# A change to a kernel

A Trainium2 kernel in Tile. Each change is traced through the code before it is run; then its result is given, and at the end why.

## The inputs

From the reference program:

~~~python
kernel_name = 'mk_adaln_attn_ffn_d1_seqx_r4_3b4c06'
~~~

The reference program's inputs, by name, type and shape:

~~~text
x: float32 [32, 64, 1024]
itok_B_0_2: int32 [32]
itok_B_0_7: int32 [32]
L0_cond_W: float32 [1024, 1024]
L0_cond_lora_A: float32 [5, 1024, 32]
L0_cond_lora_B_w: float32 [1024, 32]
L0_attn_w_qkv: float32 [1536, 1024]
L0_attn_b_qkv: float32 [1536]
L0_attn_w_o: float32 [1024, 1024]
L0_attn_b_o: float32 [1024]
L0_cond2_W: float32 [1024, 1024]
L0_cond2_Wr: float32 [8, 1024]
L0_cond2_A: float32 [8, 16, 1024]
L0_cond2_B: float32 [8, 1024, 16]
L0_ffn_W_base: float32 [1024, 1024]
L0_ffn_b_base: float32 [1024]
L0_ffn_W_router: float32 [8, 1024]
L0_ffn_A: float32 [8, 16, 1024]
L0_ffn_B: float32 [8, 1024, 16]
~~~

## The kernel

This version passes the check below. Parts that the changes do not touch are left out, as marked.

~~~python
import math
from contextlib import ExitStack
from functools import partial
import numpy as np
import concourse.bacc as bacc
import concourse.bass as bass
import concourse.tile as tile
from concourse import mybir
from concourse._compat import with_exitstack
from concourse.bass_utils import run_bass_kernel_spmd
F32 = mybir.dt.float32
I32 = mybir.dt.int32
AF = mybir.ActivationFunctionType
ALU = mybir.AluOpType
AX = mybir.AxisListType
P = 128
D = 1024
KC = D // P
B, S = 32, 64
T = B * S
HD, NH, NKV = 32, 32, 8
E, R = 8, 16
NL, LR = 5, 32
TH = T // 2
BH = TH // S
NT = TH // P
NS = TH // 512
BS = 512 // S
HB = S // 2
WG = 256
NQ = D + 2 * NKV * HD
NF = D + E * R + E
SCALE = 1.0 / math.sqrt(HD)
_C = {}
# ... lines 35 to 48 left out
NCONST = _n
# ... lines 50 to 64 left out
def block_kernel(ctx: ExitStack, tc: tile.TileContext, a, out: bass.AP):
    nc = tc.nc
    PSUM = bass.MemoryType.PSUM
    const = ctx.enter_context(tc.tile_pool(name="const", bufs=1))
    xp = ctx.enter_context(tc.tile_pool(name="xp", bufs=1))
    wp = ctx.enter_context(tc.tile_pool(name="wp", bufs=2))
    scratch = ctx.enter_context(tc.tile_pool(name="scratch", bufs=1, space=bass.MemoryType.DRAM))
    tp = ctx.enter_context(tc.tile_pool(name="tp", bufs=11))
    sm = ctx.enter_context(tc.tile_pool(name="sm", bufs=4))
    psum = ctx.enter_context(tc.tile_pool(name="psum", bufs=5, space=PSUM))
    def ps_tile(name):
        return psum.tile([P, 512], F32, tag="ps", name=name)
    def group_bank(name):
        return psum.tile([P, 512], F32, tag="bank", name=name, bufs=3)
    def tmp(name):
        return tp.tile([P, 512], F32, tag="t", name=name)
    def small(name):
        return sm.tile([P, NT, E], F32, tag="small", name=name, bufs=12)
    late = {}
    cst = const.tile([P, NCONST], F32, tag="consts", name="consts")
# ... lines 85 to 90 left out
    index = const.tile([P, B + B // 2], I32, tag="index", name="index")
    def load_x(hf):
        t = [xp.tile([P, TH], F32, tag=f"x{kc}", name=f"x{kc}_{hf}") for kc in range(KC)]
        for kc in range(KC):
            nc.sync.dma_start(t[kc], a["xT"][kc, :, hf * TH : (hf + 1) * TH])
        return t
# ... lines 97 to 109 left out
    rows_of = const.tile([P, B], I32, tag="rows_of", name="rows_of")
    lang = const.tile([P, B // 2], F32, tag="lang", name="lang")
    lbias = const.tile([P, B // 2, E], F32, tag="lbias", name="lbias")
# ... lines 113 to 128 left out
    H = KC // 2
    def by_sequence(m):
        return m.rearrange("p (b t) -> p b t", t=S)
    def weight_sums(w, name, s=None, which=range(4)):
# ... lines 133 to 135 left out
        if s is None:
            s = wp.tile([P, 4, h, P], F32, tag="s", name=f"s_{name}")
# ... lines 138 to 147 left out
    def column_sums(t, b, cols, which=range(4)):
        t1, t2, t3, t4 = (None if x is None else cols(x) for x in t)
        for j in which:
            if j == 0:
                nc.vector.tensor_sub(t1, b(0, 1), b(0, 0))
            elif j == 1:
                nc.vector.tensor_sub(t2, b(1, 1), t1)
            elif j == 2:
                nc.vector.tensor_sub(t3, b(1, 1), b(0, 1))
            else:
                nc.vector.tensor_sub(t4, b(1, 0), t2)
    class Columns:
        def __init__(self, b, n, h, tiles):
            self.b, self.n, self.h, self.tiles = b, n, h, tiles
        def make(self, kc, which=range(4)):
            whole = len(self.b(kc, 0).shape) == 2
            column_sums(
                [t and t[kc] for t in self.tiles],
                lambda i, c: self.b(i * self.h + kc, c),
                lambda t: t[:, : self.n] if whole else by_sequence(t),
                which,
            )
        def __call__(self, j, kc):
            return self.tiles[j][kc][:, : self.n]
    def columns(name, pool, b, n, h=H):
        tiles = [pool.tile([P, h, 512], F32, tag=f"sum{j}", name=f"sum{j}_{name}") for j in range(4)]
        c = Columns(b, n, h, [[t[:, kc, :] for kc in range(h)] for t in tiles])
        c.whole = tiles
        return c
    def all_column_sums(name, pool, b, n):
        t = columns(name, pool, b, n)
        t.pool = pool
        for j in range(3):
            for kc in range(H):
                t.make(kc, (j,))
        return t
    class Group:
        def __init__(self, name, w, s, t, out, extra=None, known=None, bank=group_bank, late=False):
            self.name, self.out, self.extra, self.known, self.late = name, out, extra, known, late
            self.n, self.b, self.new = t.n, t.b, bank
            self.h = t.h
            if s is None:
                self.weights = w
            else:
                self.whole(w, s)
            self.t = t
        def whole(self, w, s):
            h = self.h
            self.weights = {"11": w[:, :h, :P], "12": w[:, h:, :P], "22": w[:, h:, P:]}
            for j in range(4):
                self.weights[f"s{j + 1}"] = s[:, j]
        def right(self, x, kc):
            if x[0] == "t":
                return self.t(int(x[1]) - 1, kc)
            return self.b((int(x[0]) - 1) * self.h + kc, int(x[1]) - 1)
        def bank(self, x):
            return self.new(f"{self.name}_{x}")[:, : self.n]
        def sum(self, x):
            return tmp(f"{self.name}_{x}")[:, : self.n]
        def mult(self, ps, left, right, first=False, kcs=None):
            for kc in range(self.h) if kcs is None else kcs:
                self.last = nc.tensor.matmul(
                    ps,
                    self.weights[left][:, kc, :],
                    self.right(right, kc),
                    start=first and kc == 0,
                    stop=kc == self.h - 1,
                    skip_group_check=True,
                )
        def more(self, ps, r, c):
            if self.extra is not None:
                for lhs, rhs in self.extra(r, c):
                    nc.tensor.matmul(ps, lhs, rhs, start=False, stop=True, skip_group_check=True)
        def tell(self, r, c, add):
            if self.known is not None:
                self.known(r, c, add)
        def p1(self):
            self.x, self.add10 = self.bank("x"), self.sum("p1")
            self.mult(self.x, "11", "11", True)
            nc.scalar.copy(self.add10, self.x)
            self.tell(1, 0, self.add10)
        def p6(self):
            self.y, self.add01 = self.bank("y"), self.sum("u1")
            self.mult(self.y, "s2", "t2", True)
            nc.vector.tensor_add(self.add01, self.y, self.add10)
            self.tell(0, 1, self.add01)
        def p5(self):
            self.z = self.bank("z")
            self.mult(self.z, "s1", "t1", True)
            if not self.late:
                self.more(self.z, 1, 1)
        def p7(self):
            self.mult(self.y, "s3", "t3")
            self.add11 = self.sum("u2")
            nc.vector.tensor_add(self.add11, self.y, self.add10)
            self.tell(1, 1, self.add11)
        def out11(self):
            self.out(1, 1, self.z, self.add11)
        def p2(self):
            self.mult(self.x, "12", "21")
            if not self.late:
                self.out00()
        def out00(self):
            self.more(self.x, 0, 0)
            self.out(0, 0, self.x, None)
        def p3(self):
            self.mult(self.z, "s4", "22")
            self.more(self.z, 0, 1)
            self.out(0, 1, self.z, self.add01)
        def p4(self):
            self.mult(self.y, "22", "t4")
            if not self.late:
                self.out10()
        def out10(self):
            self.more(self.y, 1, 0)
            self.out(1, 0, self.y, self.add10)
        MAIN = ("p1", "p6", "p5", "p7", "out11", "p2", "p3", "p4")
        EARLY = ("p1", "p2", "p6", "p5", "p7", "out11", "p4", "p3")
        def main(self):
            for step in self.MAIN:
                getattr(self, step)()
        def early(self):
            for step in self.EARLY:
                getattr(self, step)()
    class Quarter(Group):
        def sum(self, x):
            if x != "u1":
                self.pair = tmp(f"{self.name}_{x}")
            at = self.n if x == "u1" else 0
            return self.pair[:, at : at + self.n]
        def begin(self):
            self.p1()
            self.p6()
        def middle(self, last=False, behind=None):
            if last:
                self.p7()
            self.p5()
            if behind is not None:
                behind()
            self.p2()
            if not last:
                self.p7()
            self.out11()
        def end(self):
            self.p4()
            self.p3()
    SEVEN = (
        *(("p1", "11", "11"), ("p6", "s2", "t2"), ("p2", "12", "21"), ("p7", "s3", "t3")),
        *(("p5", "s1", "t1"), ("p3", "s4", "22"), ("p4", "22", "t4")),
    )
    PRIOR = {"p6": "a", "p2": "a", "p7": "b", "p3": "b", "p4": "c"}
    KEPT = {"p1": "a", "p6": "b", "p7": "c", "p5": "z"}
    OUT = {"p2": (0, 0), "p3": (0, 1), "p4": (1, 0), "p5": (1, 1)}
    class RankGroup(Group):
        def __init__(self, name, w, s, t, out, rank, z_bank=group_bank):
            super().__init__(name, w, s, t, out, late=True)
            self.rank, self.z_bank = rank, z_bank
        def rows(self, ps, r, c, at):
            lhs, rhs = self.rank(r, c, slice(at * LR, (at + 1) * LR))
            nc.tensor.matmul(ps, lhs, rhs, start=False, stop=True, skip_group_check=True)
        def p5(self):
            self.z = self.z_bank(f"{self.name}_z")[:, : self.n]
            self.mult(self.z, "s1", "t1", True)
        def part(self, x, kcs):
            if x == "p5":
                if 0 in kcs:
                    self.z = self.z_bank(f"{self.name}_z")[:, : self.n]
                self.mult(self.z, "s1", "t1", True, kcs)
            else:
                self.mult(self.z, "s4", "22", kcs=kcs)
        def last_rows(self):
            self.rows(self.z, 0, 1, 3)
        def out01(self):
            self.out(0, 1, self.z, self.add01)
        def together(self, held=None):
            for at, (ps, r, c) in enumerate(((self.x, 0, 0), (self.y, 1, 0), (self.z, 1, 1))):
                self.rows(ps, r, c, at)
            if held is not None:
                held.last_rows()
            self.out11()
            self.out(0, 0, self.x, None)
            if held is not None:
                held.out01()
        def some(self, *what, held=None):
            for at, (r, c) in enumerate(what):
                self.rows(self.z if c == 1 else self.y if r == 1 else self.x, r, c, at)
            if held is not None:
                held.last_rows()
        def p4(self):
            self.mult(self.y, "22", "t4")
            self.out(1, 0, self.y, self.add10)
        def p3(self):
            self.mult(self.z, "s4", "22")
        def main(self, begun=0, held=None):
            steps = (
                *(self.p1, self.p6, self.p5, self.p7, self.p2),
                *(lambda: self.together(held), self.p4, self.p3),
            )
            for step in steps[begun:]:
                step()
    def load_w(from_, name):
        w = wp.tile([P, KC, WG], F32, tag="w", name=f"w_{name}")
        nc.sync.dma_start(w, from_)
        return w
    hp = ctx.enter_context(tc.tile_pool(name="hp", bufs=2))
    def gather(to, at):
        nc.gpsimd.indirect_dma_start(
            to, None, a["a1"], bass.IndirectOffsetOnAxis(ap=rows_of[:, at : at + 1], axis=0)
        )
    def gathered(s, new, n):
        tiles = []
        for b0 in range(0, BS, n):
            t = new(f"a1_0_{s}_{b0}")
            for b in range(n):
                gather(t[:, b, :], s * BS + b0 + b)
            tiles.append(t)
        return tiles
# ... lines 365 to 382 left out
        def stacked():
            ps = ps_tile(f"low_{hf}_{s}")
            nc.tensor.matmul(ps, stack, rows, start=True, stop=True)
            nc.scalar.copy(low[:, s * 512 : (s + 1) * 512], ps)
        return lambda: half(0), lambda: half(1), stacked
    def new_low(hf):
        return hp.tile([P, TH], F32, tag="hw", name=f"low_{hf}")
    later = []
    def done_later():
        while later:
            later.pop(0)()
    cqkv = scratch.tile([P, KC, NQ], F32, tag="cqkv", name="cqkv")
    cffn = scratch.tile([P, KC, NF], F32, tag="cffn", name="cffn")
    cf7 = scratch.tile([P, 7, 8, 2, 2, P], F32, tag="cf7", name="cf7")
    sqk = scratch.tile([P, 6, 4, H, P], F32, tag="sqk", name="sqk")
    FACTORS = ("s1", "s2", "11", "21", "12", "22", "s3", "s4")
    b1q = const.tile([P, NQ], F32, tag="b1q", name="b1q")
    b1d = const.tile([P, 6, P], F32, tag="b1d", name="b1d")
    b2s = scratch.tile([P, NF], F32, tag="b2s", name="b2s")
    wos = scratch.tile([P, 8, 4, 2, P], F32, tag="wos", name="wos")
    def differences(dst, src, n):
        v = src[:, : n * 2 * P].rearrange("p (g r o) -> p g r o", r=2, o=P)
        nc.gpsimd.tensor_sub(dst, v[:, :, 0, :], v[:, :, 1, :])
    with tc.tile_pool(name="gen", bufs=1) as gen:
        def low_rows(name, low, right, n, dst, rows=None):
            for at in range(0, n, 512):
                m = min(512, n - at)
                ps = ps_tile(f"{name}_{at}")
                for kc in range(KC):
                    nc.tensor.matmul(
                        ps[:, :m], low[:, kc, :], right[:, kc, at : at + m],
                        start=kc == 0, stop=kc == KC - 1,
                    )
                rows = tmp(f"{name}o_{at}") if rows is None else rows
                nc.scalar.copy(rows[:, :m], ps[:, :m])
                nc.scalar.dma_start(dst[:, at : at + m], rows[:, :m])
        def rank_rows(name, low, right, n, dst):
            banks = {at: ps_tile(f"{name}_{at}") for at in range(0, n, 512)}
            def stacked(at, rows):
                ps = ps_tile(f"{name}s_{at}")
                nc.tensor.matmul(ps, stack, rows, start=True, stop=True)
                nc.scalar.copy(dst[:, at : at + 512], ps)
            def half(i):
                for at, ps in banks.items():
                    for g in range(4):
                        kc = i * H + g
                        nc.tensor.matmul(
                            ps[g * LR : (g + 1) * LR], low[:, kc, :], right[:, kc, at : at + 512],
                            start=i == 0, stop=i == 1,
                        )
                    if i == 1:
                        rows = tmp(f"{name}o_{at}")
                        nc.scalar.copy(rows, ps)
                        later.append(lambda at=at, rows=rows: stacked(at, rows))
            return lambda: half(0), lambda: half(1)
        def halves(right, n):
            return lambda kc, c: right[:, kc, c * n // 2 : (c + 1) * n // 2]
        def sums_of(name, right, n):
            t = Columns(halves(right, n), n // 2, H, [None] * 4)
            def make(*which):
                for j in which:
                    s = gen.tile([P, H, 512], F32, tag=f"sum{j}", name=f"sum{j}_{name}")
                    t.tiles[j] = [s[:, kc, :] for kc in range(H)]
                    for kc in range(H):
                        t.make(kc, (j,))
            return t, make
# ... lines 449 to 451 left out
        ):
            h = n // 2
            ws, groups, sums = list(first), {}, {}
            which = (0, 1, 2, 3) if kept is None else (0, 2, 1, 3)
            def load(g):
                while len(ws) <= min(g, 3):
                    ws.append(load_w(a[inner][which[len(ws)]], f"{name}{len(ws)}"))
            def out(g, r, c, ps, add):
                o = tmp(f"{name}{g}{r}{c}")[:, :h] if kept is None else kept(g, r, c)
                if add is None:
                    nc.scalar.copy(o, ps)
                else:
                    nc.vector.tensor_add(o, ps, add)
                if diagonal and r == c:
                    d = o[:, which[g] * P : (which[g] + 1) * P]
                    nc.vector.tensor_add(d, d, ident)
                if kept is None:
                    nc.scalar.dma_start(dst[:, g + r * H, at + c * h : at + (c + 1) * h], o)
            done = list(order) if order is not None else [(0, step) for step in Group.EARLY]
            done += [(g, step) for g in range(done[-1][0] + 1, 4) for step in Group.MAIN]
            for g, step in done:
# ... lines 473 to 475 left out
                elif g not in sums and step not in parts.get(g, {}).get("steps", ()):
                    load(g + 1)
                    sums[g] = weight_sums(ws[g], f"{name}{g}")
                    if g in groups:
                        groups[g].whole(ws[g], sums[g])
                        groups[g].new = group_bank
                    else:
                        groups[g] = Group(f"{name}{g}", ws[g], sums[g], t, partial(out, g))
                getattr(groups[g], step)()
                if (g, step) in after:
                    after[g, step](ws[g] if g < len(ws) else None)
        wq = gen.tile([P, KC, D], F32, tag="right", name="wq")
        wkv = gen.tile([P, KC, NQ - D], F32, tag="wkv", name="wkv")
        w3 = gen.tile([P, KC, D], F32, tag="right", name="w3")
        w3x = gen.tile([P, KC, NF - D], F32, tag="w3x", name="w3x")
        b1 = gen.tile([P, KC, LR], F32, tag="b1", name="b1")
        w0, w1 = (wp.tile([P, KC, WG], F32, tag="w", name=f"w_cq{g}") for g in range(2))
# ... lines 493 to 496 left out
        for g in range(4):
            ahead[g] = {"steps": ("p1", "p2")}
            for left_of, ks in (("11", first_half), ("12", second_half)):
                if g < 2:
# ... lines 501 to 504 left out
        def load(to, from_):
            queue = queues.pop(0) if queues else nc.sync
            queue.dma_start(to, from_)
        def load_ahead(g, left_of, ks, part=slice(0, H)):
            ks = slice(ks.start + part.start, ks.start + part.stop)
            load(ahead[g][left_of][:, part], a["w1"][g, :, ks, outs[0]])
        def load_right(kcs, cols):
            for kc in range(kcs.start, kcs.stop):
                load(wq[:, kc, cols], a["wqkv"][:, kc, cols])
# ... lines 514 to 540 left out
        def gather_first(s):
            tags = iter(("w_os", "s_os"))
            first_pass[s] = gathered(
                s, lambda name: gen.tile([P, 4, KC * LR], F32, tag=next(tags), name=name), 4
            )
        def load_first(w):
            for half in b1q_rows:
                half()
            first_pass["x"], first_pass["low"] = load_x(0), new_low(0)
        def first_ranks(s):
            *halves_of_ranks, stacked = ranks(0, s, first_pass["x"], first_pass[s], first_pass["low"])
            for step in halves_of_ranks:
                step()
            later.append(stacked)
            if s == 0:
                gather_first(1)
        def after_first_sum(w):
            done_later()
            for kc in range(H):
                t_cq.make(kc, (3,))
            labels_and_languages()
            gather_first(0)
        def load_kv(w):
            nc.sync.dma_start(wkv, a["wqkv"][:, :, D:])
            done_later()
        multiply(
            "cq", "w1", t_cq, D, cqkv, 0, first=(w0, w1), parts=ahead,
            order=[
                *((g, step) for step in ("p1", "p2") for g in range(4)),
                (0, "p6"),
                *(
                    (at, step)
                    for g in range(4)
                    for at, step in (
                        *((g, "p5"), (g, "p7"), *([(g + 1, "p6")] if g < 3 else [])),
                        *((g, "out11"), (g, "p4"), (g, "p3")),
                    )
                ),
            ],
            after={
                (3, "p2"): load_first,
                (0, "p6"): after_first_sum,
                (1, "p3"): load_kv,
                (2, "p6"): lambda w: first_ranks(0),
                (2, "p5"): lambda w: done_later(),
                (3, "p7"): lambda w: first_ranks(1),
                (3, "out11"): lambda w: make_ckv(0, 1, 2),
                (3, "p4"): lambda w: done_later(),
            },
        )
# ... lines 591 to 593 left out
        def load_w3(w):
            nc.sync.dma_start(w3, a["w3"][:, :, :D])
            nc.sync.dma_start(w3x, a["w3"][:, :, D:])
        multiply(
            "ckv", "w1", t_ckv, NQ - D, cqkv, D,
            after={
                (0, "p1"): lambda w: b1kv_rows[1](),
                (0, "p7"): lambda w: done_later(),
                (1, "p4"): load_w3,
                (3, "out11"): lambda w: make_cf(0),
            },
# ... lines 605 to 607 left out
        b2 = hp.tile([P, TH], F32, tag="hw", name="b2").rearrange("p (k o) -> p k o", o=P)
        nc.sync.dma_start(b2, a["b2"])
        def narrow(g, w):
            for r in range(2):
                ps = ps_tile(f"cx{g}{r}")
                for kc in range(KC):
                    nc.tensor.matmul(
                        ps[:, : NF - D], w[:, kc, r * P : (r + 1) * P], w3x[:, kc, :],
                        start=kc == 0, stop=kc == KC - 1,
                    )
                o = tmp(f"cx{g}{r}")[:, : NF - D]
                nc.scalar.copy(o, ps[:, : NF - D])
                nc.scalar.dma_start(cffn[:, (0, 2, 1, 3)[g] + r * H, D:], o)
        def wo_sums(*ns):
            for n in ns:
                wo = gen.tile([P, H, WG], F32, tag="w_os", name=f"w_os{n}")
                nc.sync.dma_start(wo, a["wo"][n % 4, :, n // 4 * H : (n // 4 + 1) * H, :])
                s = gen.tile([P, 4, 2, P], F32, tag="s_os", name=f"s_os{n}")
                weight_sums(wo, None, s)
                nc.gpsimd.dma_start(wos[:, n], s)
        cf = gen.tile([P, 2, 2, 2, 512], F32, tag="wkv", name="cf")
        at_of = {left: n for n, (_, left, _) in enumerate(SEVEN)}
        def block_of(left):
            r, k = int(left[0]) - 1, int(left[1]) - 1
            return [cf[:, i, k, r, :] for i in range(2)]
        sums_of_cf = {}
        def level_one(kappa, j, x, y, op):
            s = [tmp(f"cfs{kappa}{j}{i}") for i in range(2)]
            for i in range(2):
                op(s[i], x[i], y[i])
            sums_of_cf[j] = s
        def level_two(kappa, left, x):
            def pairs(v):
                return v.rearrange("p (s o) -> p s o", s=2)
            a11, a21, a12, a22 = (pairs(v)[:, i] for v in x for i in range(2))
            s, t = (tmp(f"cft{kappa}{left}{i}") for i in range(2))
            s1, s2, s3, s4 = (pairs(v)[:, i] for v in (s, t) for i in range(2))
            nc.vector.tensor_add(s1, a21, a22)
            nc.vector.tensor_sub(s2, s1, a11)
            nc.vector.tensor_sub(s3, a11, a21)
            nc.vector.tensor_sub(s4, a12, s2)
            for at, two in enumerate((s, *x, t)):
                nc.sync.dma_start(
                    cf7[:, at_of[left], 2 * at : 2 * at + 2, kappa].rearrange("p s q o -> p s (q o)"),
                    pairs(two),
                )
        def levels(kappa, step):
# ... lines 655 to 662 left out
            elif step == "p3":
# ... lines 664 to 666 left out
                two("s1", s[1])
            elif step == "p4":
                one(2, s[1], b11, v.tensor_sub)
                two("s2", s[2])
            elif step == "p6":
                one(4, b12, s[2], v.tensor_sub)
                two("s4", s[4])
            else:
                two("12", b12)
        def first_w(w):
            narrow(2, w)
            first_pass["w4"] = load_w(cqkv[:, :, 4 * WG : 5 * WG], "qk04")
        multiply(
            "cf", "w2", t_cf, D, None, 0, diagonal=True, kept=lambda g, r, c: cf[:, g % 2, r, c, :],
            after={
                (0, "p1"): lambda w: (narrow(0, w), wo_sums(0)),
                (0, "p7"): lambda w: (low_rows("b2x", b2, w3x, NF - D, b2s[:, D:]), wo_sums(1)),
                (0, "p3"): lambda w: wo_sums(2),
                (1, "p6"): lambda w: wo_sums(3),
                (1, "p7"): lambda w: wo_sums(4),
                (1, "out11"): lambda w: levels(0, "out11"),
                (1, "p2"): lambda w: levels(0, "p2"),
                (1, "p3"): lambda w: levels(0, "p3"),
                (1, "p4"): lambda w: narrow(1, w),
                (2, "p6"): lambda w: (levels(0, "p4"), wo_sums(5)),
                (2, "p7"): lambda w: wo_sums(6),
                (2, "out11"): lambda w: levels(0, "p6"),
                (2, "p3"): lambda w: (levels(0, "p7"), wo_sums(7)),
                (2, "p4"): first_w,
                (3, "out11"): lambda w: levels(1, "out11"),
                (3, "p2"): lambda w: levels(1, "p2"),
                (3, "p3"): lambda w: levels(1, "p3"),
                (3, "p4"): lambda w: ([levels(1, step) for step in ("p4", "p6", "p7")], narrow(3, w)),
            },
        )
        b2f_rows = gen.tile([P, 2, 512], F32, tag="w3x", name="b2f_rows")
# ... lines 703 to 706 left out
    late["logits"] = const.tile([P, KC, 32], F32, tag="wr", name="wr")
    nc.sync.dma_start(late["logits"], a["wr2"])
    in_order.close()
    def load_late():
        nc.sync.dma_start(late["logits"][:, :, E : 2 * E], cffn[:, :, NF - E :])
    def gates_of(n, hf, lgv, more):
        nm = f"r{n}_{hf}"
        def wide(v):
            return v.unsqueeze(2).to_broadcast([P, NT, E])
        def one(name):
            return sm.tile([P, NT], F32, tag="one", name=f"{name}{nm}", bufs=10)
# ... lines 718 to 720 left out
        def first_max(lv, k):
            m = one(f"m{k}")
            nc.vector.tensor_reduce(m, lv, AX.X, ALU.max)
            eq = small(f"eq{k}{nm}")
            nc.vector.tensor_tensor(eq, lv, wide(m), ALU.is_equal)
            nc.vector.tensor_mul(eq, eq, em)
            i = one(f"i{k}")
            nc.vector.tensor_reduce(i, eq, AX.X, ALU.min)
            oh = small(f"oh{k}{nm}")
            nc.vector.tensor_tensor(oh, em, wide(i), ALU.is_equal)
            return m, oh
# ... lines 732 to 746 left out
        gates = late["pool"].tile([P, NT, E, R], F32, tag="gates", name=f"gates{nm}")
        nc.gpsimd.tensor_copy(gates, oh1.unsqueeze(3).to_broadcast([P, NT, E, R]))
        return gates
    def gates_turned(n, hf, gates):
        nm, turned = f"r{n}_{hf}", []
        for s in range(NS):
            gp = ps_tile(f"gp{nm}_{s}")
# ... lines 754 to 760 left out
            nc.scalar.copy(gs, gp)
            turned.append(gs)
        return turned
    def scaled(n, hf, h, gs):
        nm = f"r{n}_{hf}"
        both = hp.tile([P, TH], F32, tag="hw", name=f"hw{nm}")
        hw = [both[:, s * 512 : (s + 1) * 512] for s in range(NS)]
        for s in range(NS):
            nc.vector.tensor_mul(hw[s], h[s], gs[s])
        return hw
    def scoped(name, bufs=1, side="left"):
        return pools.enter_context(tc.tile_pool(name=name, bufs=bufs, side=side, reuse_waits="tile"))
    def new_q(hf):
        return scoped(f"q{hf}").tile([P, 2, BH, 4, S], F32, tag="q", name=f"q_{hf}")
    for hf in range(2):
        x = first_pass["x"] if hf == 0 else load_x(hf)
        def x_half(kc, c, x=x):
            return x[kc].rearrange("p (b c t) -> p b c t", c=2, t=S)[:, :, c, :]
# ... lines 779 to 787 left out
        def in_place_of(j, name):
            return xt.pool.tile([P, 4, 512], F32, tag=f"sum{j - 1}", name=f"{name}_{hf}")
# ... lines 790 to 797 left out
        def low_half(c, low=low):
            return low.rearrange("p (b c t) -> p b c t", c=2, t=S)[:, :, c, :]
        k = act.tile([P, 2, BH, S], F32, tag="k", name=f"k_{hf}")
        v = act.tile([P, 4, 2, NKV * HD], F32, tag="v", name=f"v_{hf}")
        def rope(oc, s, raw):
            bs = slice(s, BH, 2)
            dst = q[:, oc // 4, bs, oc % 4, :] if oc < KC else k[:, oc - KC, bs, :]
            c3 = cos.unsqueeze(1).to_broadcast([P, BS, S])
            s3 = sin.unsqueeze(1).to_broadcast([P, BS, S])
            t2 = tmp(f"t2_{hf}_{oc}_{s}")
            rv, t2v = by_sequence(raw), by_sequence(t2)
            nc.vector.stream_shuffle(t2, raw, [i ^ 1 for i in range(32)])
            nc.vector.tensor_mul(dst, t2v, s3)
            nc.gpsimd.tensor_mul(t2v, rv, c3)
            rotated()
            unfinished.append((dst, dst, t2v))
        unfinished = []
        def rotated():
            while unfinished:
                nc.vector.tensor_add(*unfinished.pop())
        def qk_pair(g, z_bank=group_bank, sums=range(4)):
# ... lines 819 to 827 left out
                    def key_block(x, kb):
                        return None if x is None else x.rearrange("p (b k t) -> p k b t", k=2, t=HB)[:, kb]
# ... lines 830 to 840 left out
            def rank(r, c, rows):
                b = b1d[rows, g, :] if (r, c) == (0, 1) else b1q[rows, (2 * g + r) * P : (2 * g + r + 1) * P]
                return b, low_half(c)[rows]
# ... lines 844 to 847 left out
            else:
                s = wp.tile([P, 4, H, P], F32, tag="s", name=f"s_qk{hf}{g}")
# ... lines 850 to 854 left out
        def v_turned(c, banks=(group_bank, group_bank)):
            for i in range(2):
                ps = banks[i](f"v_{hf}_{c}_{i}")
                for n in range(4):
                    kb, r = n // 2, n % 2
                    at = (2 * kb + i) * P
                    nc.tensor.transpose(ps[:, n * P : (n + 1) * P], v_blocks[r, c][:, at : at + P], ident)
                nc.scalar.copy(v[:, 2 * c + i].rearrange("p k o -> p (k o)"), ps)
        def sequences(u):
            c, i = u % 4 // 2, u % 2
            return [8 * i + 2 * n + c for n in range(4)]
# ... lines 866 to 883 left out
        def rows_of_keys(v):
            v = v.rearrange("p (n k) -> p n k", k=3 * HB)
            return v[:, :, :HB], v[:, :, HB:]
        def wide(v, n):
            return v.unsqueeze(2).to_broadcast([P, 8, n])
        def masked(u, sc=None, pairs=range(2)):
            sc = sc or scores(u)
            for two in pairs:
                e = ep.tile([P, 1024], F32, tag="e", name=f"e_{hf}_{u}_{two}")[:, : 24 * HB]
                for i in range(2):
                    nc.vector.transpose(e[:, 12 * HB * i : 12 * HB * (i + 1)], sc[2 * two + i][:, : 12 * HB])
                diagonal = e.rearrange("p (n k t) -> p n k t", k=3, t=HB)[:, :, 0::2]
                upper = mask.unsqueeze(1).unsqueeze(1).to_broadcast([P, 8, 2, HB])
                nc.gpsimd.tensor_add(diagonal, diagonal, upper)
                units.setdefault(u, []).append(e)
        def maxima(u, pairs=range(2)):
            for two in pairs:
                top = sm.tile([P, 2, 8], F32, tag="top", name=f"top_{hf}_{u}_{two}", bufs=4)
                es = rows_of_keys(units[u][two])
                for i in range(2):
                    nc.vector.tensor_reduce(top[:, i], es[i], AX.X, ALU.max, negate=True)
                tops.setdefault(u, []).append(top)
                nc.gpsimd.tensor_add(es[0], es[0], wide(top[:, 0], HB))
        def exponentials(u, pairs=range(2)):
            for two in pairs:
                top = tops[u][two]
                tot = sm.tile([P, 2, 8], F32, tag="tot", name=f"tot_{hf}_{u}_{two}", bufs=4)
                es = rows_of_keys(units[u][two])
                for n in range(8):
                    nc.scalar.activation(
                        es[1][:, n], es[1][:, n], AF.Exp, bias=top[:, 1, n : n + 1], accum_out=tot[:, 1, n : n + 1]
                    )
                nc.scalar.activation(es[0], es[0], AF.Exp)
                tots.setdefault(u, []).append(tot)
        def normalised(u):
            if u not in tots:
                exponentials(u)
            tops.pop(u)
            for two, tot in enumerate(tots.pop(u)):
                es = rows_of_keys(units[u][two])
                nc.vector.tensor_reduce(tot[:, 0], es[0], AX.X, ALU.add)
                nc.vector.reciprocal(tot, tot)
                for i in range(2):
                    nc.gpsimd.tensor_mul(es[i], es[i], wide(tot[:, i], (i + 1) * HB))
        def turned(u, to):
            to = to.rearrange("p j k -> p (j k)")[:, : 48 * HB]
            for two, e in enumerate(units.pop(u)):
                nc.vector.transpose(to[:, two * 24 * HB : (two + 1) * 24 * HB], e)
            return to.rearrange("p (j m k) -> p j m k", j=4, m=4)
        def values(us, turned):
            g = us[0] // 4
            av = [ps_tile(f"av_{hf}_{us[0]}_{n}").rearrange("p (i k) -> p i k", i=2) for n in range(4)]
            for i, u in enumerate(us):
                for kb in range(2):
                    for j in range(4):
                        for n in range(4):
                            rows, head = slice(n * HB, (n + 1) * HB), 4 * g + j
                            to = av[n][j * HD : (j + 1) * HD, i].rearrange("p (m t) -> p m t", m=4)
                            nc.tensor.matmul(
                                to[:, :, kb * HB :],
                                v[rows, u % 4, kb, head * HD : (head + 1) * HD],
                                turned[i][rows, j, :, (0, S)[kb] : (S, 3 * HB)[kb]],
                                start=kb == 0,
                                stop=kb == 1,
                                skip_group_check=True,
                            )
            for n in range(4):
                b = sequences(us[0])[n]
                to = q[:, g, b : b + 8 * len(us) - 7 : 8].rearrange("p i m t -> p i (m t)")
                nc.scalar.copy(to, av[n][:, : len(us)])
        with tc.issue_after(late["sum"].ins) if hf == 1 else ExitStack():
            pair = qk_pair(4)
        if hf == 0:
            with tc.manual_schedule(engines={mybir.EngineType.PE}):
                for do in (pair.p1, pair.p6, pair.p5, pair.p7, pair.p2):
                    do()
                for kc in range(H):
                    xt.make(kc, (3,))
        else:
            with tc.manual_schedule(engines={mybir.EngineType.PE}):
                for do in first_halves:
                    do()
                pair.p1()
                for do in second_halves + (pair.p6,) + sums + (pair.p5, pair.p7):
                    do()
                for kc in range(H):
# ... lines 970 to 977 left out
        pair.out01()
        if hf == 0:
            load_late()
        def o_columns(G):
            return lambda kc, c: q[:, G, c::2, kc, :]
        def o_load(G, p):
            nm = f"o{hf}{G}{p}"
            w = wp.tile([P, 2, H, WG], F32, tag="w", name=f"w_{nm}")
            s = wp.tile([P, 2, 4, 2, P], F32, tag="s", name=f"s_{nm}")
            for i in range(2):
                nc.sync.dma_start(w[:, i], a["wo"][2 * p + i, :, G * H : (G + 1) * H, :])
                nc.sync.dma_start(s[:, i], wos[:, 4 * G + 2 * p + i])
            return w, s
        def o_sums(G, tiles, i, which=range(4)):
            b0, b1 = 4 * i, 4 * i + 4
            def b(i, c):
                return q[:, G, 2 * b0 + c : 2 * b1 : 2, 2 * i : 2 * i + 2, :]
            column_sums(tiles, b, lambda t: t.rearrange("p k (b t) -> p b k t", t=S)[:, b0:b1], which)
        def o_pairs(G, p, ws, t, banks):
            nm = f"o{hf}{G}{p}"
            w, s = ws
            last = (G, p) == (1, 1)
            def group(i):
                g = 2 * p + i
                def known(r, c, add):
                    if last:
                        xo = x_half(g + r * H, c)
                        nc.gpsimd.tensor_add(xo, xo, by_sequence(add))
                def out_o(r, c, ps, add):
                    xo = x_half(g + r * H, c)
                    bias = bo[:, g + r * H : g + r * H + 1]
                    to, more = (xo, xo) if last or add is None else (by_sequence(add), by_sequence(add))
                    if G == 0:
                        nc.vector.scalar_tensor_tensor(to, by_sequence(ps), bias, more, ALU.add, ALU.add)
                    else:
                        nc.vector.tensor_add(to, by_sequence(ps), more)
                    if to is not xo:
                        nc.gpsimd.tensor_add(xo, xo, to)
                return Group(f"{nm}{i}", w[:, i], s[:, i], t, out_o, None, known, banks[i])
            return [group(i) for i in range(2)]
        with tc.manual_schedule():
            rotated()
            pair, held = qk_pair(2), None
            for u in range(2):
                g = pair
                g.p1()
                g.p6()
                if u == 0:
                    g.p5()
                    masked(u)
                else:
                    masked(u)
                    g.p5()
                maxima(u)
                g.p7()
                g.p2()
                normalised(u)
                if u == 1:
                    pair = qk_pair(5, sums=(0, 1))
                g.together(held)
                if u == 0:
                    pair = qk_pair(3, ps_tile)
                held = g
                g.p4()
                if (u, hf) == (1, 0):
                    w, s = pair.w_and_s
                    weight_sums(w, None, s, (2, 3))
                    nc.gpsimd.dma_start(sqk[:, 5], s)
                g.p3()
            g, ws = pair, {}
            g.p1()
            g.p6()
            held.last_rows()
            held.out01()
            ws[0] = turned(0, in_place_of(2, "ws0"))
            masked(2)
            g.p7()
            maxima(2)
            exponentials(2)
            g.p2()
            ws[1] = turned(1, in_place_of(3, "ws1"))
            g.some((0, 0), (1, 0))
            g.out(0, 0, g.x, None)
            masked(3)
            rotated()
            g.p4()
            wo0 = o_load(0, 0)
            maxima(3)
            g.part("p5", (0, 1))
            normalised(2)
            v_turned(0, (group_bank, ps_tile))
            exponentials(3)
            g.part("p5", (2, 3))
            g.some((1, 1))
            g.out11()
            ws[2] = turned(2, in_place_of(4, "ws2"))
            values((0, 1), ws)
            g.part("p3", (0, 1))
            g.some((0, 1))
            normalised(3)
            masked(4)
            g.part("p3", (2, 3))
            g.out01()
            ws[3] = turned(3, in_place_of(1, "ws3"))
            two = [in_place_of(j, f"sums_o{j}") for j in (2, 3)]
            t0 = [t[:, 2 * i : 2 * i + 2] for t in two for i in range(2)]
            ot = Columns(o_columns(0), 512, 2, [[t[:, kc, :] for kc in range(2)] for t in t0])
            pairs = o_pairs(0, 0, wo0, ot, (group_bank, group_bank))
            pairs[0].p1()
            v_turned(1)
            maxima(4)
            pairs[0].p2()
            values((2, 3), {0: ws[2], 1: ws[3]})
            pairs[1].p1()
            exponentials(4, (0,))
            for which in ((0, 1), (2, 3)):
                for i in range(2):
                    o_sums(0, t0, i, which)
                if 0 in which:
                    masked(5)
                    pairs[1].p2()
                    pairs[0].p6()
            exponentials(4, (1,))
            with tc.issue_after(pairs[1].last.ins):
                wo1 = o_load(0, 1)
            pairs += o_pairs(0, 1, wo1, ot, (group_bank, group_bank))
            for u in range(4, 8):
                o = pairs[u - 4]
                if u > 6:
                    o.p1()
                if u == 7:
                    ws = turned(u, in_place_of((4, 1)[u % 2], f"ws{u}"))
                    t1 = [ep.tile([P, 1024], F32, tag="e", name=f"sumo{hf}{j}") for j in range(4)]
                    t1 = [t.rearrange("p (k n) -> p k n", k=2) for t in t1]
                    o_sums(1, t1, 0)
                if u == 4:
                    normalised(4)
                    maxima(5)
                    exponentials(5)
                else:
                    o.p6()
                if u < 7:
                    ws = turned(u, in_place_of((4, 1)[u % 2], f"ws{u}"))
                if u < 6:
                    masked(u + 2)
                o.p5()
                o.p7()
                o.out11()
                if u < 7:
                    normalised(u + 1)
                if u > 5:
                    o.p2()
                if u == 6:
                    wo0 = o_load(1, 0)
                if u > 5:
                    values((u,), [ws])
                    o.p4()
                else:
                    if u == 4:
                        pairs[2].p1()
                    values((u,), [ws])
                    o.p4()
                o.p3()
                if u < 6:
                    maxima(u + 2)
                    exponentials(u + 2)
            o_sums(1, t1, 1)
            ot = Columns(o_columns(1), 512, 2, [[t[:, kc, :] for kc in range(2)] for t in t1])
            wo1 = o_load(1, 1)
            pairs = o_pairs(1, 0, wo0, ot, (group_bank, ps_tile))
            pools.close()
            yp = scoped(f"sums_y{hf}", side="right")
            xt = columns(f"y{hf}", yp, x_half, 512)
            for p in range(2):
                for step in ("p1", "p6", "p5", "p7", "p2", "out11", "p4", "p3"):
                    for o in pairs:
                        getattr(o, step)()
                    if p == 1 and step in ("p5", "out11"):
                        xt.make(("p5", "out11").index(step))
                pairs = o_pairs(1, 1, wo1, ot, (group_bank, ps_tile))
            attention.close()
        gathers = []
        if hf == 0:
            ffn_pools, pools = pools, ExitStack()
            next_q = new_q(1)
            next_pools, pools = pools, ffn_pools
            for b in range(BH):
                gathers.append(partial(gather, next_q[:, 1, b].rearrange("p m t -> p (m t)"), BH + b))
        late["pool"] = fp = scoped(f"ffn{hf}", side="right")
        b2f = fp.tile([P, NF], F32, tag="b2f", name=f"b2f_{hf}")
        nc.sync.dma_start(b2f, b2s)
        b3 = fp.tile([P, D], F32, tag="b3", name=f"b3_{hf}")
        nc.sync.dma_start(b3, a["b3"])
        es = fp.tile([P, 2, 512], F32, tag="es", name=f"es_{hf}")
        et = fp.tile([P, 2, 512], F32, tag="et", name=f"et_{hf}")
        for kc in range(2, H):
            xt.make(kc)
        def right_of(right):
            if right[0] == "t":
                t = xt.whole[1 if right == "t4" else int(right[1]) - 1]
                return lambda kc, c: t[:, kc, c * 256 : (c + 1) * 256]
            k, c0 = int(right[0]) - 1, int(right[1]) - 1
            return lambda kc, c: x_half(k * H + kc, c0)[:, c * 4 : c * 4 + 4]
        def inner_columns(n):
            right = SEVEN[n][2]
            s = wp.tile([P, 2, 4, 2, P], F32, tag="s", name=f"s_f{hf}{n}")
            s = s.rearrange("p a b c o -> p (a b c o)").rearrange("p (j k o) -> p j k o", j=4, k=2)
            t = Columns(right_of(right), 256, 2, [[s[:, j, kc, :] for kc in range(2)] for j in range(4)])
            if right[0] == "t":
                whole = xt.whole[1 if right == "t4" else int(right[1]) - 1]
                column_sums(
                    [s[:, j] for j in range(4)],
                    lambda i, c: whole[:, 2 * i : 2 * i + 2, c * 256 : (c + 1) * 256],
                    lambda t: t,
                )
            else:
                for j in range(4):
                    for kc in range(2):
                        t.make(kc, (j,))
            return t
        ts = {}
        lg = ps_tile(f"lg_{hf}")
        def logit_rows(c):
            rows = ps_tile(f"lgrows_{hf}_{c}")
            for kc in range(KC):
                at = kc % 4 * 32
                nc.tensor.matmul(
                    rows[at : at + 32],
                    late["logits"][:, kc, :],
                    x_half(kc, c),
                    start=(kc < 4),
                    stop=(kc >= 4),
                )
            rs = tmp(f"lgs_{hf}_{c}")
            nc.scalar.copy(rs, rows)
            return rs
        def logits(c, rs):
            for i in range(4):
                t = 4 * c + i
                nc.tensor.matmul(
                    lg[:, t * 2 * E : (t + 1) * 2 * E],
                    rs[:, i * P : (i + 1) * P],
                    parts,
                    start=True,
                    stop=True,
                )
        w = wp.tile([P, KC, WG], F32, tag="w", name=f"w_h{hf}")
        nc.sync.dma_start(w[:, :, :P], a["a2"])
        nc.sync.dma_start(w[:, :, P:], cffn[:, :, D : D + P])
        h = {}
        def out_h(r, c, ps, add):
            h[r, c] = tmp(f"h{hf}{r}{c}")
            if add is None:
                nc.scalar.copy(h[r, c], ps)
            else:
                nc.vector.tensor_add(h[r, c], ps, add)
        b11, b21, b12, b22 = b2f[:, :512], b2f[:, 512:D], b3[:, :512], b3[:, 512:]
        nc.gpsimd.tensor_add(es[:, 0], b21, b22)
        nc.gpsimd.tensor_sub(es[:, 1], es[:, 0], b11)
        nc.gpsimd.tensor_sub(b21, b11, b21)
        experts = {"11": b11, "12": b12, "22": b22, "s1": es[:, 0], "s2": es[:, 1], "s3": b21, "s4": es[:, 1]}
        def experts_difference(n):
            d = fp.tile([P, 2 * P], F32, tag="bd", name=f"bd_{hf}_{n}", bufs=3)
            v = experts[SEVEN[n][1]]
            nc.gpsimd.tensor_sub(d, v[:, : 2 * P], v[:, 2 * P :])
            return d
        hw, acc, ring = {}, {}, []
        def accumulator(x):
            if x == "c":
                acc[x] = acc["a"]
                return
            pool, tag = {"a": (yp, "sum3"), "b": (fp, "b"), "z": (yp, "sum2")}[x]
            acc[x] = pool.tile([P, 4, 512], F32, tag=tag, name=f"{x}_f{hf}")
        def quarter(n, q):
            step, _, _ = SEVEN[n]
            if len(ring) < 2:
                ring.append(wp.tile([P, KC, WG], F32, tag="w", name=f"w_f{hf}{q}"))
            w = ring[q].rearrange("p s (k o) -> p s k o", o=P)
            for part in (slice(0, 3), slice(4, 8)):
                nc.sync.dma_start(
                    w[:, part].rearrange("p s k o -> p (s k) o"),
                    cf7[:, n, part, :, q].rearrange("p s k o -> p (s k) o"),
                )
            prior, kept = acc.get(PRIOR.get(step)), acc.get(KEPT.get(step))
            r, c = OUT.get(step, (None, None))
            outs = {}
            def part(t, m, half):
                return t[:, 2 * q + m, half * 256 : (half + 1) * 256]
            def known(m, half, add):
                if prior is not None:
                    to = part(prior if kept is None else kept, m, half)
                    late["sum"] = nc.gpsimd.tensor_add(to, part(prior, m, half), add)
            def out_f(m, half, ps, add):
# ... lines 1271 to 1280 left out
                if not outs and q:
                    outs["pair"] = fp.tile([P, 2, 512], F32, tag="gates", name=f"o_{hf}_{step}")
# ... lines 1283 to 1291 left out
            def extra(m, half):
                _, left, right = SEVEN[n]
                if (m, half) == (0, 1):
                    lhs = differences_of[n][:, q * P : (q + 1) * P]
                else:
                    lhs = experts[left][:, (q + 2 * m) * P : (q + 2 * m + 1) * P]
                yield lhs, through[right][:, half * 256 : (half + 1) * 256]
# ... lines 1299 to 1305 left out
        def sums_out(group):
            n, q = group.n_q
            if SEVEN[n][0] == "p5":
                for m in range(2):
                    z, b, oc = (acc[x][:, 2 * q + m] for x in "zb"), None, 4 + q + 2 * m
                    z, b = z
                    nc.gpsimd.tensor_add(b, b, z)
                    o = tmp(f"o_{hf}_{oc}_1")
                    nc.vector.scalar_tensor_tensor(
                        o, z, bb[:, oc : oc + 1], acc["c"][:, 2 * q + m], ALU.add, ALU.add
                    )
                    nc.scalar.dma_start(out[oc, :, hf, 1, :], o)
        with tc.manual_schedule(engines={mybir.EngineType.PE, mybir.EngineType.Pool}):
            rs = [logit_rows(c) for c in range(2)]
            group = Group(f"h{hf}", w, weight_sums(w, f"h{hf}"), xt, out_h)
            group.p1()
            for c in range(2):
                logits(c, rs[c])
# ... lines 1324 to 1326 left out
            gates2 = gates_of("2", hf, lgv[:, :, 0, :], lbias[:, hf * NT : (hf + 1) * NT, :])
            for step in ("p2", "p6", "p5", "p7", "out11"):
                getattr(group, step)()
            ts[0] = inner_columns(0)
            gs = gates_turned("2", hf, gates2)
            group.p4()
            group.p3()
            hw[0] = scaled("2", hf, [h[0, c] for c in range(2)], gs)
# ... lines 1335 to 1353 left out
            def next_turned():
                late["gs"] = gates_turned("3", hf, late["gates"])
# ... lines 1356 to 1390 left out
def _paired(w):
    return w.reshape(KC, P, 2, 4, P).transpose(3, 1, 0, 2, 4).reshape(4, P, KC, 2 * P)
def _chunked(w):
    return w.reshape(KC, P, -1).transpose(1, 0, 2)
def _by_member(w):
    s = w.shape[1:]
    return w.reshape(2, 4, 4, HD, *s).swapaxes(1, 2).reshape(-1, *s)
# ... lines 1398 to 1417 left out
):
# ... lines 1419 to 1422 left out
    arrays = {
# ... lines 1424 to 1426 left out
        "index": np.concatenate(
            [
                np.tile(n(itok_B_0_2), (P, 1)),
# ... lines 1430 to 1452 left out
    aps = {
        name[3:]: nc.dram_tensor(name, v.shape, mybir.dt.from_np(v.dtype), kind="ExternalInput").ap()
        for name, v in arrays.items()
    }
    out = nc.dram_tensor("outT", (KC, P, 2, 2, 512), F32, kind="ExternalOutput").ap()
# ... lines 1458 to 1463 left out
~~~

## The check

Each version is built for the chip and then run in the instruction-level simulator with its race detector on. The run must end, and the outputs must be finite and agree with the reference within bounds. A version can fail by a data race, a semaphore race, a deadlock, NaN or inf, wrong values, a read of memory that it has not written, or a refusal by the build. The simulator fills memory that was never written with NaN and refuses most reads of bytes that still belong to an earlier tile. Tile gives a tile its slot at its first write; tiles of one tag take their slots in the order in which the code first writes them, while other ready work may be reordered; a deadlock over slots is found when the kernel is built.

## Change 1, to the kernel above

~~~diff
--- before.py
+++ after.py
@@ -1105,38 +1105,37 @@
                 o = pairs[u - 4]
                 if u > 6:
                     o.p1()
-                if u == 7:
-                    ws = turned(u, in_place_of((4, 1)[u % 2], f"ws{u}"))
+                    ws[u] = turned(u, in_place_of((4, 1)[u % 2], f"ws{u}"))
+                if u > 4:
+                    o.p6()
+                    values((u - 1,), [ws[u - 1]])
+                else:
+                    masked(6)
+                    normalised(4)
+                    maxima(5)
+                    exponentials(5)
+                if u > 6:
                     t1 = [ep.tile([P, 1024], F32, tag="e", name=f"sumo{hf}{j}") for j in range(4)]
                     t1 = [t.rearrange("p (k n) -> p k n", k=2) for t in t1]
                     o_sums(1, t1, 0)
-                if u == 4:
-                    normalised(4)
-                    maxima(5)
-                    exponentials(5)
                 else:
-                    o.p6()
-                if u < 7:
-                    ws = turned(u, in_place_of((4, 1)[u % 2], f"ws{u}"))
-                if u < 6:
-                    masked(u + 2)
+                    ws[u] = turned(u, in_place_of((4, 1)[u % 2], f"ws{u}"))
                 o.p5()
                 o.p7()
                 o.out11()
+                if u == 5:
+                    masked(7)
                 if u < 7:
                     normalised(u + 1)
                 if u > 5:
                     o.p2()
+                if u == 4:
+                    pairs[2].p1()
                 if u == 6:
                     wo0 = o_load(1, 0)
-                if u > 5:
-                    values((u,), [ws])
-                    o.p4()
-                else:
-                    if u == 4:
-                        pairs[2].p1()
-                    values((u,), [ws])
-                    o.p4()
+                o.p4()
+                if u > 6:
+                    values((u,), [ws[u]])
                 o.p3()
                 if u < 6:
                     maxima(u + 2)
~~~

### Trace

1. The hunk, in order.
 - At u == 7, `turned(7)` still follows `o.p1()`, and the result goes into `ws[u]`. It touches `e` tiles and tags `sum3`/`sum0`.
 - For u > 4, `o.p6()` and then `values((u - 1,), [ws[u - 1]])` run: tag `bank`, four `ps` tiles, and q.
 - For u == 4, `masked(6)` now comes first, ahead of `normalised(4)`, `maxima(5)`, `exponentials(5)`. It takes two new `e` tiles and the score banks.
 - The `t1` tiles (four of tag `e`) and `o_sums(1, t1, 0)` run at u == 7, after `values(6)`. For u < 7, `turned(u)` runs at that place.
 - `masked(7)` moves behind `out11` at u == 5.
 - `pairs[2].p1()` runs at u == 4 before `o.p4()`; `values(7)` runs after the last `p4`.

2. Names: does `ws[u]` exist as a mapping? `g, ws = pair, {}` makes a dict, and keys 0 to 3 are filled before the loop. `values((4,), [ws[4]])` indexes a one-item list by i = 0. Key 4 is written at u=4 and read at u=5; 5 is read at u=6; 6 and 7 are read at u=7. Each key is written before it is read.

3. Are the turned tiles overwritten too early? `(4, 1)[u % 2]` gives `sum3` for u=4 and u=6, and `sum0` for u=5 and u=7. `values(4)` runs at u=5, before `turned(6)`. `values(5)` runs at u=6, before `turned(7)`. At u=7 `turned(7)` writes `sum0` while `ws[6]` is still in `sum3`. Earlier, ws[2] and ws[3] were consumed by `values((2, 3), ...)`. No two live tiles need one slot here.

4. Does `o_sums(1, t1, 0)` read finished values? With i=0 it reads sequences 0,2,4,6 and 1,3,5,7 of q group 1. `sequences(4)` is 0,2,4,6 and `sequences(6)` is 1,3,5,7. `values(4)` is issued at u=5, and `values(6)` at u=7 directly before the sums. `o_sums(1, t1, 1)` covers sequences 8 to 15, written by `values(5)` and `values(7)`, and it stands after the loop. The data order holds.

5. PSUM tag `bank`, three slots. Entering the loop, `pairs[0].y` is live; the x of both first groups was released by `out00`. u=4: z0, then x2 by `pairs[2].p1()`, makes three; `p4` and `p3` release y0 and z0. u=5: y1, z1 with x2, three. u=6: y2, z2 with x2, three, and `p2` releases x2. u=7: x3, y3, z3. The count never reaches four.

6. Tag `ps`, five slots. `values` takes four and its copies by `nc.scalar.copy(to, ...)` follow in the same call. The `scores` body is left out; `sc[2 * two + i]` shows four tiles, read by the transposes inside `masked`. Whether `masked(6)`'s scores find their banks depends on nothing later that is printed.

7. Statistics: `maxima(6)` ends u=4, after `masked(6)`; `maxima(7)` ends u=5, after `masked(7)`. `normalised(5)` follows `exponentials(5)`, and the `top` and `tot` tiles keep two units at a time in four slots. That part has the order it needs.

8. Tag `e`: how many tiles are live at the moved `masked(6)`? A unit takes two tiles in `masked` (`for two in pairs`), and they are last read by `turned`, through `units.pop(u)` and `nc.vector.transpose(to..., e)`.
 - masked(0), masked(1): units 0,1, four tiles.
 - turned(0), masked(2): units 1,2, four.
 - turned(1), masked(3): units 2,3, four.
 - turned(2), masked(4): units 3,4, four.
 - turned(3), masked(5): units 4,5, four.
 - Old loop, u=4: turned(4), then masked(6): units 5,6, four. At u=7, `t1` takes four after turned(7).
 - New loop, u=4: masked(6) comes before turned(4). Units 4, 5 and 6 are live, so six tiles.

9. Is there room for six? The `ep` pool's line, with its bufs, is left out. Its upper limit follows from SBUF. Bytes per partition live during attention, from printed shapes: x 8 × 4096 = 32768; `t` 11 × 2048 = 22528; `w` 2 × 8192 and `s` 2 × 8192 = 32768; `hw` 2 × 4096 = 8192; q 32768; k 8192; v 8192; `sum0` to `sum3` 4 × 8192 = 32768. This makes 178176. Const: b1q 6144, b1d 3072, wr 1024, lbias 512, giving 188928. `small` 12 × 256 = 3072 gives 192000, and `one` 320 gives 192320.
 Six `e` tiles of 4096 would give 216896. The Trainium skill's SBUF page puts usable space near 208 KiB = 212992, so six exceed it by 3904 even without the unseen constants. Five give 212800, and `index` (192) with `rows_of` (128) already pass the limit. The passing kernel therefore has at most four slots for `e`; the old order needs exactly four.

10. Can the scheduler get around it by running turned(4) first? The whole section stands under `with tc.manual_schedule():` with no engine list, where sections elsewhere name engines to restrict it. Read that way, every engine keeps code order. The first write of unit 6's first tile is `nc.vector.transpose(e[...], sc[...])`, on VectorE. It needs a slot of unit 4 or 5. Unit 4's slots are released only after `turned(4)`, a VectorE transpose later in the same order, behind `normalised(4)`, which also has VectorE work. Unit 5 is released later still, at u=5. The transpose waits for a release that stands behind it on its own queue. That is a cycle over slots, and the build finds it.

11. Does `masked(7)` add another? At u=5 it follows turned(5), with unit 6 alone live, so four tiles: no second cycle. `t1` at u=7 comes after turned(7) with all units popped, four tiles as well.

12. Weighing. Names, data order, `sum` tags and banks close. The `e` tag does not: `masked(6)` demands six tiles where space admits at most four, and the release sits later on the same engine. The left-out `ep` line and the reading of `manual_schedule()` carry the remaining doubt. The forecast is a slot deadlock found when the kernel is built, before any value is computed.

Verdict before the run: it deadlocks (chance of passing: 7 in 100).

### Result

The version deadlocked.

~~~text
DeadlockException: Deadlock detected!
Tile x0_1_4145 (needed by I-4153, InstDMACopy from kernel.py::95) is waiting for a slot of tag 'x0' of pool 'xp' (bufs=1); all of that tag's slots are held by x0_0_239.
Tile x1_1_4146 (needed by I-4154, InstDMACopy from kernel.py::95) is waiting for a slot of tag 'x1' of pool 'xp' (bufs=1); all of that tag's slots are held by x1_0_240.
Tile x2_1_4147 (needed by I-4155, InstDMACopy from kernel.py::95) is waiting for a slot of tag 'x2' of pool 'xp' (bufs=1); all of that tag's slots are held by x2_0_241.
Tile x3_1_4148 (needed by I-4156, InstDMACopy from kernel.py::95) is waiting for a slot of tag 'x3' of pool 'xp' (bufs=1); all of that tag's slots are held by x3_0_242.
Tile x4_1_4149 (needed by I-4157, InstDMACopy from kernel.py::95) is waiting for a slot of tag 'x4' of pool 'xp' (bufs=1); all of that tag's slots are held by x4_0_243.
Tile x5_1_4150 (needed by I-4158, InstDMACopy from kernel.py::95) is waiting for a slot of tag 'x5' of pool 'xp' (bufs=1); all of that tag's slots are held by x5_0_244.
Tile x6_1_4151 (needed by I-4159, InstDMACopy from kernel.py::95) is waiting for a slot of tag 'x6' of pool 'xp' (bufs=1); all of that tag's slots are held by x6_0_245.
Tile x7_1_4152 (needed by I-4160, InstDMACopy from kernel.py::95) is waiting for a slot of tag 'x7' of pool 'xp' (bufs=1); all of that tag's slots are held by x7_0_246.
Tile w_o010_2988 (needed by I-2990, InstDMACopy from kernel.py::988) is waiting for a slot of tag 'w' of pool 'wp' (bufs=2); all of that tag's slots are held by w_o000_2240, w_o001_2628.
Tile e_0_6_0_2670 (needed by I-2671, InstStreamTranspose from kernel.py::894) is waiting for a slot of tag 'e' of pool 'e0' (bufs=4); all of that tag's slots are held by e_0_4_0_2425, e_0_4_1_2429, e_0_5_0_2598, e_0_5_1_2602.
If the tiles on a line above must be live at the same time, raise bufs= for their tag or give some of them another tag.
  line 1457, in kernel: with tile.TileContext(nc) as tc:
~~~

## Trying a fix

Steps 8 and 10 found this fault. The message's last tile line is its root: `e_0_6_0_2670`, written by the transpose I-2671, waits while units 4 and 5 hold all four slots of pool `e0`. `masked(6)` must follow `turned(4)`; the `w` and `x` waits are likely downstream.

~~~diff
--- before.py
+++ after.py
@@ -1111,5 +1111,4 @@
                     values((u - 1,), [ws[u - 1]])
                 else:
-                    masked(6)
                     normalised(4)
                     maxima(5)
@@ -1121,4 +1120,6 @@
                 else:
                     ws[u] = turned(u, in_place_of((4, 1)[u % 2], f"ws{u}"))
+                if u == 4:
+                    masked(6)
                 o.p5()
                 o.p7()
~~~

With `turned(4)` first, unit 4's two `e` tiles are released and units 5 and 6 need four slots. `masked(7)` also finds two free. The delayed `values` calls keep each turned tile until read, and `bank` stays at three. The remaining risk is the left-out `scores` body: `masked(7)` now runs with all three `bank` slots held, but `masked(0)` already does so in the passing kernel. A pass is expected. Chance of passing: 90 in 100.

The patched version passed the check.

The pass confirms that four `e` slots suffice once `masked(6)` follows `turned(4)`, and that the left-out `scores` finds its banks at the new place of `masked(7)`; the patched version was not run on a chip. The patch cures the fault and gives up only the early `masked(6)`. The delayed `values` calls and the later `masked(7)` stay.

## Why change 1 failed

A slot is free for the next tile of its tag only after the last use of the tile that holds it. That comes from Tile's slot allocation. Before the change, each `turned(u)` in the loop stood before `masked(u + 2)`, so no more than two units held `e` tiles at once. Where `tc.manual_schedule()` keeps code order, no scheduler can bring the freeing read forward.

On a chip. The build stops while the instructions are being ordered, so no program exists and nothing reaches a chip.

The trace in hindsight. The forecast was right, and steps 8 and 10 decided it. Step 1 is false where it says that `turned(7)` touches "tags `sum3`/`sum0`": with u = 7, `(4, 1)[u % 2]` is 1, so the only such tag is `sum0`. Step 9 had to infer at most four slots because the `ep` line is left out; the message gives bufs=4. Step 10 read `manual_schedule()` with no engine list as holding every engine, a reading that the result supports. Step 11 found no second cycle at `masked(7)`, and the pass of the patched version bears that out. Step 6 left the banks of the left-out `scores` open for `masked(6)` at its early place; the message names no waiting tile of tag `ps` or `bank`.

To carry over. When a call that takes new tiles is moved across the call that last reads old tiles of the same tag, count the tag's live tiles at the new place against its slots, and check whether the freeing read stands behind the new write in a fixed engine order, or waits for it through work on another engine.
